# A change to a kernel

A Trainium2 kernel in raw Bass. Each change is traced through the code before it is run; then its result is given, and at the end why.

## The inputs

The reference program's inputs, by name, type and shape:

~~~text
L0_attn_x: float32 [32, 256, 128]
L0_attn_w_qkv: float32 [384, 128]
L0_attn_w_out: float32 [128, 128]
L0_attn_b_out: float32 [128]
L0_attn_random_features: float32 [64, 8]
L0_ffn_wqkv: float32 [2, 128, 1536]
L0_ffn_q_scale: float32 [2, 64]
L0_ffn_k_scale: float32 [2, 64]
L0_ffn_wo: float32 [2, 512, 128]
L0_ffn_ln_g: float32 [2, 128]
L0_ffn_ln_b: float32 [2, 128]
L0_ffn_w1: float32 [2, 128, 682]
L0_ffn_b1: float32 [2, 682]
L0_ffn_w2: float32 [2, 341, 128]
L0_ffn_b2: float32 [2, 128]
~~~

## The kernel

This version passes the check below. Parts that the changes do not touch are left out, as marked.

~~~python
from contextlib import ExitStack
import numpy as np
import concourse.bass as bass
from concourse import mybir
F32 = mybir.dt.float32
BF16 = mybir.dt.bfloat16
ALU = mybir.AluOpType
ACT = mybir.ActivationFunctionType
AX = mybir.AxisListType
P = 128
TPB = 2
ROWS = 257
HEADS_A, DIM_A, FEAT = 16, 8, 64
GH = 8
HEADS, DH, WIN = 8, 64, 64
UH = 4
EPS_LN, EPS_A = 1e-5, 1e-6
MASKED = -2.0 ** 100
def rotary_tables(tokens):
    half = np.arange(0, DH, 2, dtype=np.float32)
    inv = (1.0 / np.power(np.float32(10000.0), half / np.float32(DH))).astype(np.float32)
# ... lines 22 to 24 left out
    base = (half + np.float32(0.4 * DH)) / np.float32(1.4 * DH)
# ... lines 26 to 28 left out
    sign = np.concatenate([-np.ones(DH // 2), np.ones(DH // 2)])[None, :]
    tabs = [np.cos(fr) * sc * 8.0, sign * np.sin(fr) * sc * 8.0, np.cos(fr) / sc, sign * np.sin(fr) / sc]
    out = np.stack(tabs).astype(np.float32)
    return np.ascontiguousarray(out.reshape(4, tokens // P, P, DH).transpose(2, 0, 1, 3).reshape(P, -1))
def window_masks():
# ... lines 34 to 36 left out
    before = np.where(i > j, MASKED, 0.0)
# ... lines 38 to 40 left out
    both = [np.concatenate([first, odd], 0), np.concatenate([even, odd], 0)]
    return np.ascontiguousarray(np.stack([np.tile(m, (1, UH)) for m in both], 1).astype(np.float32).reshape(P, -1))
# ... lines 43 to 51 left out
def build(nc, x, w_qkv, w_out, b_out, rf, wqkv, q_scale, k_scale, wo, ln_g, ln_b, w1, b1, w2, b2, out,
          upto=5):
    B, N, D = x.shape
    assert N == TPB * P and D == P
    L, _, QKV = wqkv.shape
    INNER = QKV // 3
# ... lines 58 to 67 left out
    with ExitStack() as ctx:
        def sb(name, shape, dt=F32):
            return ctx.enter_context(nc.sbuf_tensor(name, shape, dt))
        def sem(name):
            return ctx.enter_context(nc.semaphore(name))
        x1_d = nc.dram_tensor("x1_d", [B, N, D], F32, kind="Internal").ap()
        y_d = [nc.dram_tensor(f"y{n}_d", [B, ROWS, D], F32, kind="Internal").ap() for n in range(2 * L)]
        ident = sb("ident", [P, P])
        ident_b = sb("ident_b", [P, P], BF16)
        zrow = sb("zrow", [B, D])
        half_neg = sb("half_neg", [P, 16])
        tabs = sb("tabs", [P, 4, TPB, DH])
        masks_f = sb("masks_f", [P, TPB, UH * P])
        masks = sb("masks", [P, TPB, UH * P], BF16)
# ... lines 82 to 87 left out
        bout = sb("bout", [P, D])
        wqkv_s = sb("wqkv_s", [P, L, QKV])
        wo_s = sb("wo_s", [P, L, INNER // P, D])
        w1_s = sb("w1_s", [P, L, 2 * HID])
        w2_s = sb("w2_s", [P, L, HC, D])
        scales = sb("scales", [P, 2 * L, 2, DH])
        ltab = sb("ltab", [P, L, 4, TPB, DH])
        lngb = sb("lngb", [P, L, 2])
        b1_s = sb("b1_s", [P, L, 2, HC])
        b2_s = sb("b2_s", [P, L, D])
        pairs = [ctx.enter_context(nc.psum_tensor(f"banks{2 * n}", [P, 1024], F32)) for n in range(4)]
        psA = [pairs[n][:, :] for n in range(4)]
        bank = [pairs[n // 2][:, 512 * (n % 2):512 * (n % 2) + 512] for n in range(8)]
# ... lines 101 to 106 left out
        set_done = sem("set_done")
# ... lines 108 to 110 left out
        def load(eng, dst, src):
            eng.dma_start(dst, src).then_inc(w_in, 16)
            n_w[0] += 16
        def load_late(eng, dst, src):
            eng.dma_start(dst, src).then_inc(late_in, 16)
            n_late[0] += 16
        block = ctx.enter_context(nc.Block())
        def setup_sync(sp):
# ... lines 119 to 128 left out
            load(sp, bout[:, :], b_out.rearrange("(a d) -> a d", a=1).broadcast_to([P, D]))
        def late_loads(sp, part):
            if part == 0:
# ... lines 132 to 135 left out
                load_late(sp, wqkv_s[:], wqkv.rearrange("l p n -> p l n"))
# ... lines 137 to 139 left out
            if part % 2 == 1:
                load_late(sp, wo_s[:, l], wo[l].rearrange("(c p) d -> p c d", p=P))
# ... lines 142 to 147 left out
            else:
# ... lines 149 to 151 left out
                load_late(sp, b2_s[:, l, :], b2[l:l + 1, :].broadcast_to([P, D]))
                for s, src in enumerate((q_scale, k_scale)):
                    load_late(sp, scales[:, 2 * l + s, 0, :], src[l:l + 1, :].broadcast_to([P, DH]))
                    load_late(sp, scales[:, 2 * l + s, 1, 0:DH // 2],
                              src[l:l + 1, DH // 2:DH].broadcast_to([P, DH // 2]))
                    load_late(sp, scales[:, 2 * l + s, 1, DH // 2:DH],
                              src[l:l + 1, 0:DH // 2].broadcast_to([P, DH // 2]))
        def setup_gpsimd(pool):
            nc.gpsimd.memset(ident[:], 0.0).then_inc(set_c, 1)
            pool.wait_ge(set_c, 1)
            nc.gpsimd.affine_select(out=ident[:], in_=ident[:], compare_op=ALU.not_equal, fill=1.0, base=0,
                                    pattern=[[-1, P]], channel_multiplier=1).then_inc(set_c, 1)
            nc.gpsimd.memset(half_neg[:], -0.5).then_inc(set_c, 1)
        def setup_vector(dve):
            nc.vector.memset(zrow[:], 0.0)
# ... lines 167 to 174 stand in the diff
            nc.vector.tensor_scalar(rfa[:], rfb[:], FEAT ** -0.5, None, ALU.mult)
# ... lines 176 to 182 stand in the diff
            nc.vector.tensor_copy(masks[:], masks_f[:]).then_inc(set_done, 1)
            for l in range(L):
                for a in range(4):
                    s = scales[:, 2 * l + a // 2, a % 2, :].unsqueeze(1).broadcast_to([P, TPB, DH])
                    nc.vector.tensor_tensor(ltab[:, l, a], tabs[:, a], s, ALU.mult).then_inc(set_done, 1)
        def late_done(eng):
            eng.wait_ge(set_done, N_LATE)
            eng.wait_ge(late_in, n_late[0])
# ... lines 191 to 195 left out
        def setup_done(eng):
            eng.wait_ge(set_done, N_SET)
            eng.wait_ge(set_c, 3)
            eng.wait_ge(w_in, n_w[0])
# ... lines 200 to 204 left out
        xa = sa("xa", [P, 2, TPB, D])
# ... lines 206 to 209 left out
        a_xn = sa("a_xn", [P, TPB, D])
# ... lines 211 to 219 left out
        a_y = sa("a_y", [P, TPB, D])
        xr = sa("xr", [P, 2, TPB, D])
        a_y2 = sa("a_y2", [P, TPB, D])
# ... lines 223 to 227 left out
        a_x1 = sa("a_x1", [P, 2, TPB, D])
        a_yo = sa("a_yo", [P, 2, TPB, D])
        A = {k: sem("A_" + k) for k in (
            "x_in0", "x_in1", "st", "mv", "ve", "rs", "xn", "xT_ps", "xT", "qk_ps", "v_ps", "sq", "v", "ss_ps",
            "ss", "nrm", "kf_ps", "kf", "qf_ps", "qf", "kv_ps", "kv", "o_ps", "rd", "o", "oT_ps", "oT", "w_ps",
            "y", "xr_in0", "xr_in1", "kvT_ps", "kvT", "rs_xn", "mv2", "mv3", "st2", "ve2", "rs2", "yn", "x1", "st3", "ve3", "rs3", "yo", "out0", "out1")}
        only_a.close()
        FT = 2 * TPB
        f_h = sb("f_h", [P, 2, FT, D])
        f_y = sb("f_y", [P, 2, FT, D])
        f_x1 = sb("f_x1", [P, 2, FT, D])
# ... lines 239 to 242 left out
        f_xn = sb("f_xn", [P, FT, D])
# ... lines 244 to 246 left out
        f_yb = sb("f_yb", [P, 2, FT, D])
        f_yn = sb("f_yn", [P, 2, FT, D])
# ... lines 249 to 252 left out
        f_ln = sb("f_ln", [P, FT, D])
        f_o = sb("f_o", [P, 2, FT, D])
        hs = sb("hs", [P, 2, TPB, D])
        yt = sb("yt", [P, 2, TPB, D])
        hT = sb("hT", [P, TPB, P])
        qraw = sb("qraw", [P, TPB, INNER])
        sq = sb("sq", [P, 2 * INNER])
        ss = sb("ss", [P, 2 * TPB, 2 * HEADS])
        rr = sb("rr", [P, 2 * TPB, 2 * HEADS])
        m1k = sb("m1k", [P, INNER])
        m2k = sb("m2k", [P, INNER])
        ka = sb("ka", [P, INNER])
        m1q = sb("m1q", [P, INNER])
        m2q = sb("m2q", [P, INNER])
        qrot = sb("qrot", [P, TPB, INNER])
# ... lines 268 to 287 stand in the diff
        def until(eng, s, v):
            if isinstance(v, int) and v <= 0:
                return
            eng.wait_ge(s, v)
        def apart(eng):
            eng.sem_inc(passed, 1)
        def inv_std(pool, ve, rs, mv, stats_ready, v, ve_sem, rs_sem):
            until(pool, stats_ready, v)
            apart(pool)
            nc.gpsimd.tensor_scalar(ve, mv, EPS_LN, None, ALU.add).then_inc(ve_sem, 1)
            pool.wait_ge(ve_sem, v)
            nc.gpsimd.tensor_tensor(rs, ve, half_neg[:, 0:ve.shape[-1]], ALU.pow).then_inc(rs_sem, 1)
        def stats(dve, src, st, mv, tiles, st_sem, v, mv_sem):
# ... lines 301 to 303 left out
            apart(dve)
# ... lines 305 to 307 left out
        def normal(dst, src, mv, rs, t):
            return nc.vector.tensor_scalar(dst[:, t, :], src[:, t, :], mv[:, t, 0:1], rs[:, t:t + 1],
                                           ALU.subtract, ALU.mult)
        class Stages:
            def __init__(self, i):
                def held(d):
                    return not isinstance(i, int) or 0 <= i - d < B
                self.load, self.pre, self.ahead = held(-3), held(-2), held(-1)
                self.now, self.behind, self.tail, self.last = held(0), held(1), held(2), held(3)
        def steps(eng, step, between=None):
            parts = {0: 0, 1: 1, 2: 2, B - 1: 3, B: 4}
            def one(i, odd=True):
                step(i, Stages(i), odd=odd)
                if between and isinstance(i, int) and i in parts:
# ... lines 322 to 324 left out
            with eng.Fori(5, B - 4, 2) as i:
                one(i)
                one(i + 1, odd=False)
            for i in range(B - 3, B + 3):
                one(i)
        def par_of(i, odd):
            return i % 2 if isinstance(i, int) else int(odd)
        def a_sync(sp, i, on, odd=True):
# ... lines 333 to 352 left out
        def a_pool(pool, i, on, odd=True):
            p = par_of(i, odd)
            k = i - 2
            if on.tail:
                inv_std(pool, a_ve2[:], a_rs2[:], a_mv2[:, :, 1], A["mv2"], k + 1, A["ve2"], A["rs2"])
                pool.wait_ge(A["yn"], k + 1)
                pool.wait_ge(A[f"xr_in{p}"], 16 * half_count(k))
                until(pool, A[f"out{p}"], 32 * (half_count(k) - 1))
                nc.gpsimd.tensor_tensor(a_x1[:, p], a_y2[:], xr[:, p], ALU.add).then_inc(A["x1"], 1)
            if on.pre:
                inv_std(pool, a_ve[:], a_rs[:], a_mv[:, :, 1], A["mv"], i + 3, A["ve"], A["rs"])
            if on.tail:
                inv_std(pool, a_ve3[:], a_rs3[:], a_mv3[:, :, 1], A["mv3"], k + 1, A["ve3"], A["rs3"])
        def a_act(act, i, on, odd=True):
            p = par_of(i, odd)
            n = i - 1
            if on.now:
                act.wait_ge(A["qk_ps"], i + 1)
                nc.scalar.activation(a_sq[:], bank[4][:], ACT.Square)
                nc.scalar.copy(qkT[:, p].rearrange("p a n -> p (a n)"), bank[4][:]).then_inc(A["sq"], 1)
            if on.behind:
                act.wait_ge(A["qf_ps"], n + 1)
                until(act, A["o_ps"], n)
                for g in range(2):
                    nc.scalar.activation(qf[:, 4 * g:4 * g + 4].rearrange("p j n -> p (j n)"), psA[g], ACT.Exp
                                         ).then_inc(A["qf"], 1)
            if on.now:
# ... lines 380 to 382 left out
                act.wait_ge(A["v_ps"], i + 1)
                until(act, A["kvT_ps"], i - 1)
                for t in range(TPB):
                    e = nc.scalar.copy(vaug[:, p, t, :, 0, :],
                                       bank[7][:, N + t * P:N + (t + 1) * P].rearrange("p (j e) -> p j e", e=16))
                e.then_inc(A["v"], 1)
            if on.ahead:
                act.wait_ge(A["xT_ps"], i + 2)
                nc.scalar.copy(a_xT[:], bank[6][:, 0:N]).then_inc(A["xT"], 1)
            if on.now:
# ... lines 393 to 395 left out
                for g in range(2):
                    nc.scalar.activation(kf[:, :, 512 * g:512 * g + 512].rearrange("p t (c n) -> p c t n", c=2),
                                         psA[g].rearrange("p (c t n) -> p c t n", c=2, t=TPB), ACT.Exp
                                         ).then_inc(A["kf"], 1)
        def a_pe(pe, i, on, odd=True):
# ... lines 401 to 418 left out
            if on.now:
                pe.wait_ge(A["sq"], i + 1)
                nc.tensor.matmul(bank[4][:], hones[:], a_sq[:], start=True, stop=True).then_inc(A["ss_ps"], 1)
            if on.tail:
# ... lines 423 to 426 left out
                m.then_inc(A["w_ps"], 1)
# ... lines 428 to 439 left out
            if on.now:
# ... lines 441 to 445 left out
                m.then_inc(A["v_ps"], 1)
# ... lines 447 to 468 left out
            if on.behind:
# ... lines 470 to 480 left out
                m.then_inc(A["o_ps"], 1)
        def a_dve(dve, i, on, odd=True):
# ... lines 483 to 485 left out
            if on.tail:
                dve.wait_ge(A["o_ps"], k + 1)
                nc.vector.tensor_scalar(a_rd[:], bank[7][:, N:2 * N], EPS_A, None, ALU.add).then_inc(A["rd"], 1)
                dve.wait_ge(A["rd"], 2 * k + 1)
                nc.vector.reciprocal(a_rr[:], a_rd[:]).then_inc(A["rd"], 1)
                dve.wait_ge(A["rd"], 2 * k + 2)
                until(dve, A["w_ps"], k)
                nc.vector.tensor_tensor(a_oT[:], bank[7][:, 0:N], a_rr[:], ALU.mult).then_inc(A["o"], 1)
# ... lines 494 to 502 left out
            if on.last:
                l = i - 3
                dve.wait_ge(A["rs3"], l + 1)
                until(dve, A[f"out{1 - p}"], 32 * (half_count(l) - 1))
# ... lines 507 to 509 left out
            if on.tail:
                dve.wait_ge(A["w_ps"], k + 1)
                nc.vector.tensor_tensor(a_y[:], bank[7][:, 0:N].rearrange("p (t d) -> p t d", d=D),
                                        bout[:].unsqueeze(1).broadcast_to([P, TPB, D]), ALU.add).then_inc(A["y"], 1)
                dve.wait_ge(A["y"], k + 1)
                stats(dve, a_y, a_st2, a_mv2, TPB, A["st2"], 2 * (k + 1), A["mv2"])
            if on.behind:
# ... lines 517 to 520 left out
                until(dve, A["o_ps"], n)
# ... lines 522 to 528 left out
            if on.tail:
# ... lines 530 to 533 left out
                j.then_inc(A["yn"], 1)
            if on.pre:
                dve.wait_ge(A[f"x_in{p}"], 16 * half_count(i + 2))
                until(dve, A["rs"], i + 2)
                stats(dve, xa[:, p], a_st, a_mv, TPB, A["st"], 2 * (i + 3), A["mv"])
            if on.tail:
                dve.wait_ge(A["x1"], k + 1)
                stats(dve, a_x1[:, p], a_st3, a_mv3, TPB, A["st3"], 2 * (k + 1), A["mv3"])
        def half_count(n):
            return n // 2 + 1
# ... lines 544 to 549 stand in the diff
                self.n = l * B + self.b
                self.x = 2 * self.n + self.t
                self.l = l
# ... lines 553 to 564 stand in the diff
                until(sp, T["hT_ps"], 2 * n - 2)
                for c, row in ((0, 1), (1, 0)):
                    sp.dma_start(hs[:, q, :, 64 * c:64 * c + 64],
                                 y_d[2 * l][bass.ds(b, 1), row:row + N, 64 * c:64 * c + 64].rearrange(
                                     "b (t p) d -> p (b t) d", p=P)).then_inc(T[f"h_in{q}"], 16)
            def load_y(b, q):
                until(sp, T["yn"], 2 * (l * B + b) - 2)
                sp.dma_start(yt[:, q], y_d[2 * l][bass.ds(b, 1), 1:ROWS, :].rearrange(
                    "b (t p) d -> p (b t) d", p=P)).then_inc(T[f"y_in{q}"], 16)
            def store(b, q):
                sp.wait_ge(T["yn"], 2 * (l * B + b) + 2)
                sp.dma_start(y_d[2 * l + 1][bass.ds(b, 1), 1:ROWS, :].rearrange("b (t p) d -> p (b t) d", p=P),
                             yn[:, q]).then_inc(T[f"out{q}"], 16)
            def early_values(X):
# ... lines 579 to 597 stand in the diff
                    return
                r = 2 * X.p + X.t
                pool.wait_ge(T["ss"], X.x + 1)
# ... lines 601 to 640 stand in the diff
                act.wait_ge(T["nb"], X.x + 1)
                until(act, T[("pe_ps", "po_ps")[e]], X.x)
                for j in range(UH):
# ... lines 644 to 717 stand in the diff
                dve.wait_ge(T["rr"], X.x + 1)
                dve.wait_ge(T["ka"], X.x + 1)
                until(dve, T["kT_ps"], X.x - 1)
                nc.vector.tensor_tensor(krot[:, X.t, :].rearrange("p (h d) -> p h d", d=DH),
# ... lines 722 to 867 stand in the diff
                for c in range(UH):
                    for w in range(2):
                        for e in range(2):
                            r = 64 * e
                            own = kT[r:r + 64, X.p, c, 1 - X.t, :]
                            q = qT[r:r + 64, X.t, c, 64 * w:64 * w + 64]
                            o = bank[e][64 * w:64 * w + 64, c * P:(c + 1) * P]
                            if w == 1:
                                m = nc.tensor.matmul(o, q, own, start=False, stop=True, skip_group_check=True)
                                if c == UH - 1 and e == 1:
                                    m.then_inc(T["s_ps"], 1)
                            elif X.t == 0:
                                nc.tensor.matmul(o[:, 0:64], q, own[:, 0:64], start=False, stop=True,
                                                 skip_group_check=True)
# ... lines 882 to 900 stand in the diff
            with eng.Fori(4, B - 2, 2) as i:
                step(i, 0)
                step(i + 1, 1)
            for i in range(B - 2, B + 2):
                step(i, i % 2)
        def halves(eng, l, slot):
            def step(i, p):
                for s in range(2):
                    slot(eng, l, i, p, s)
            return step
        M = B // 2
        A_BANK = (4, 5, 1)
        FIRST, REST = range(2), range(2, HC)
        def f_sync(sp, l, i, odd=False, load_next=True):
# ... lines 915 to 917 left out
            if not isinstance(m, int):
                apart(sp)
            until(sp, G["yb"], 1 * (m - 1))
            if not isinstance(m, int):
                apart(sp)
# ... lines 923 to 931 left out
            if l == L - 1 and isinstance(i, int) and i < 2:
# ... lines 933 to 939 left out
        def f_in_count(l, i):
            return 96 * (M // 2 * l) + 96 * half_count(i)
        def f_store(sp, l, i, odd=False):
            p = par_of(i, odd)
            m = l * M + i
            src, ready = (f_o, "o") if l == L - 1 else (f_yn, "yn")
# ... lines 946 to 954 left out
            if l == L - 1 and not (isinstance(i, int) and i + 2 >= M):
                f_x1_in(sp, i + 2, odd)
        def f_pool(pool, l, i, odd=False):
            p = par_of(i, odd)
            m = l * M + i
            inv_std(pool, f_ve[:], f_rs[:], f_mv[:, :, 1], G["mv"], m + 1, G["ve"], G["rs"])
        def f_pool_bias(pool, l, i, odd=False):
            p = par_of(i, odd)
            m = l * M + i
            until(pool, G["yn"], m - 1)
            nc.gpsimd.tensor_tensor(f_yb[:, p], f_y[:, p], b2_s[:, l, :].unsqueeze(1).broadcast_to([P, FT, D]),
                                    ALU.add).then_inc(G["yb"], 1)
        def f_pool_end(pool, l, i, odd=False):
            if l == L - 1:
# ... lines 969 to 971 left out
                pool.wait_ge(G[f"x1_in{p}"], 32 * half_count(i))
                until(pool, G[f"out{p}"], 32 * (M // 2 * l) + 32 * (half_count(i) - 1))
                nc.gpsimd.tensor_tensor(f_o[:, p], f_ln[:], f_x1[:, p], ALU.add).then_inc(G["o"], 1)
# ... lines 975 to 996 left out
        def f_dve_turned(dve, l, i, odd=False):
# ... lines 998 to 1001 left out
            nc.vector.tensor_scalar(f_hT[:, p, :], bank[0][:], lngb[:, l, 0:1], lngb[:, l, 1:2], ALU.mult, ALU.add
                                    ).then_inc(G["hT"], 1)
        def f_dve_gate(dve, l, i, chunks, odd=False):
            p = par_of(i, odd)
            m = l * M + i
            until(dve, G["w_ps"], m - 1)
            for c in chunks:
# ... lines 1009 to 1011 left out
                nc.vector.scalar_tensor_tensor(out=f_u[0:w, p, c, :], in0=bank[A_BANK[c]][0:w, :],
                                               scalar=b1_s[0:w, l, 0, c:c + 1], in1=f_g[0:w, c, :],
                                               op0=ALU.add, op1=ALU.mult).then_inc(G["u"], 1)
        def f_dve_out(dve, l, i, odd=False):
# ... lines 1016 to 1018 left out
            dve.wait_ge(G["w_ps"], m + 1)
            if l < L - 1:
                until(dve, G[f"out{p}"], 32 * (half_count(i) - 1) + 32 * (M // 2 * l))
            elif isinstance(i, int) and i < 2:
                until(dve, G[f"out{p}"], 32 * (M // 2 * l))
            nc.vector.tensor_tensor(f_yn[:, p].rearrange("p t d -> p (t d)"), f_yb[:, p].rearrange("p t d -> p (t d)"),
                                    bank[6 + p][:], ALU.add).then_inc(G["yn"], 1)
            if l == L - 1:
                dve.wait_ge(G["yn"], m + 1)
# ... lines 1028 to 1037 left out
        def f_pe_turn(pe, l, i, odd=False):
            m = l * M + i
            pe.wait_ge(G["xn"], m + 1)
            until(pe, G["hT"], m)
# ... lines 1042 to 1044 left out
        def f_pe_up(pe, l, i, chunks, odd=False):
            p = par_of(i, odd)
            m = l * M + i
            pe.wait_ge(G["hT"], m + 1)
# ... lines 1049 to 1057 left out
        def f_pe_down(pe, l, i, odd=False):
# ... lines 1059 to 1061 left out
            until(pe, G["yn"], m - 1)
# ... lines 1063 to 1066 left out
            j.then_inc(G["w_ps"], 1)
# ... lines 1068 to 1080 left out
        def phase(eng, k):
            eng.wait_ge(phase_end, k)
        @block.sync
        def _(sp):
            setup_sync(sp)
            steps(sp, lambda *a, **k: a_sync(sp, *a, **k), lambda part: late_loads(sp, part))
            for p in range(2):
                sp.wait_ge(A[f"out{p}"], 16 * B)
            sp.wait_ge(zero_out, 16 * 2 * L)
            sp.sem_inc(phase_end, 1)
            for l in range(L):
                phase(sp, 2 * l + 1)
                t_steps(sp, lambda i, p: t_sync(sp, l, i, p))
                for p in range(2):
                    sp.wait_ge(T[f"out{p}"], 8 * B * (l + 1))
# ... lines 1096 to 1170 left out
~~~

## The check

Each version is built for the chip and then run in the instruction-level simulator with its race detector on. The run must end, and the outputs must be finite and agree with the reference within bounds. A version can fail by a data race, a semaphore race, a deadlock, NaN or inf, wrong values, a read of memory that it has not written, or a refusal by the build. The simulator fills memory that was never written with NaN and refuses most reads of bytes that still belong to an earlier tile.

## Change 1, to the kernel above

~~~diff
--- before.py
+++ after.py
@@ -167,8 +167,6 @@
             nc.vector.memset(rfb[:], 0.0).then_inc(set_id, 1)
             nc.vector.memset(kvb[:], 0.0).then_inc(set_done, 1)
             nc.vector.memset(vaug[:], 1.0).then_inc(set_done, 1)
-            nc.vector.memset(vt[:], 1.0).then_inc(set_done, 1)
-            nc.vector.memset(ve[:], 1.0).then_inc(set_done, 1)
             dve.wait_ge(set_c, 2)
             nc.vector.tensor_copy(ident_b[:], ident[:]).then_inc(set_done, 1)
             dve.wait_ge(w_in, n_w[0])
@@ -176,7 +174,7 @@
             for c in range(4):
                 dve.wait_ge(set_ps, c + 1)
                 nc.vector.tensor_copy(wT[:, c, :], bank[c][:, 0:P]).then_inc(set_done, 1)
-        N_SET = 4 + 1 + 4
+        N_SET = 2 + 1 + 4
         N_LATE = N_SET + 1 + 4 * L
         def setup_late(dve):
             dve.wait_ge(late_in, n_late[0])
@@ -268,20 +266,21 @@
         krot = sb("krot", [P, TPB, INNER])
         qT = sb("qT", [P, TPB, 4, P])
         kT = sb("kT", [P, 2, 4, TPB, P])
-        vt = sb("vt", [P, 2, TPB, HEADS, DH + 1])
-        ve = sb("ve", [P, 2, HEADS, DH + 1])
+        vt = sb("vt", [P, 2, TPB, HEADS, DH])
+        ve = sb("ve", [P, 2, HEADS, DH])
         mx = sb("mx", [P, 2 * UH])
         nb = sb("nb", [P, TPB, 2 * UH])
         pr = sb("pr", [P, 2, UH, P])
         pT = sb("pT", [P, 2, UH, P])
+        ls = sb("ls", [P, 2, UH])
         rl = sb("rl", [P, 2, UH])
-        ot = sb("ot", [P, TPB, INNER])
         oT = sb("oT", [P, TPB, 4, P])
         yn = sb("yn", [P, 2, TPB, D])
         T = {k: sem("T_" + k) for k in (
             "h_in0", "h_in1", "y_in0", "y_in1", "ve0", "ve1", "hT_ps", "hT", "q_ps", "k_ps", "v_ps", "q", "qs", "ks", "v",
             "ss", "ssm", "rr", "qm", "qrot", "km", "ka", "krot", "qT_ps", "qT", "kT_ps", "kT", "s_ps", "mx", "nb",
-            "pe", "po", "pe_ps", "po_ps", "pTe", "pTo", "o_ps", "rl", "o", "oT_ps", "oT", "w_ps", "yn", "out0", "out1")}
+            "pe", "po", "le", "lo", "ne", "no", "pe_ps", "po_ps", "pTe", "pTo", "o_ps", "oT", "w_ps", "yn",
+            "out0", "out1")}
         G = {k: sem("F_" + k) for k in (
             "in0", "in1", "x1_in0", "x1_in1", "st", "mv", "ve", "rs", "xn", "hT_ps", "hT", "g_ps", "a_ps", "g", "u", "yb", "w_ps", "yn",
             "st2", "mv2", "ve2", "rs2", "ln", "o", "out0", "out1")}
@@ -544,6 +543,7 @@
         class Tile:
             def __init__(self, l, i, p, s, lag):
                 back, self.t = divmod(s - lag, 2)
+                self.end = 2 * B * (l + 1)
                 self.b = i + back
                 self.live = not isinstance(i, int) or 0 <= self.b < B
                 self.p = (p + back) % 2
@@ -553,12 +553,16 @@
         def swapped(on, src, dst, l, a, t):
             s4 = src.rearrange("p (h c d) -> p h c d", c=2, d=DH // 2)[:, :, ::-1, :]
             d4 = dst.rearrange("p (h c d) -> p h c d", c=2, d=DH // 2)
-            sin = ltab[:, l, a + 1, t, :].rearrange("p (c d) -> p c d", c=2).unsqueeze(1).broadcast_to([P, HEADS, 2, DH // 2])
+            sin = ltab[:, l, a + 1, t, :].rearrange("p (c d) -> p c d", c=2).unsqueeze(1).broadcast_to(
+                [P, HEADS, 2, DH // 2])
             return on.tensor_tensor(d4, s4, sin, ALU.mult)
         def straight(on, src, dst, l, a, t):
             cos = ltab[:, l, a, t, :].unsqueeze(1).broadcast_to([P, HEADS, DH])
             return on.tensor_tensor(dst.rearrange("p (h d) -> p h d", d=DH), src.rearrange("p (h d) -> p h d", d=DH),
                                     cos, ALU.mult)
+        def passed_tile(eng, s, X, d):
+            v = X.x + d + 1
+            until(eng, s, min(v, X.end) if isinstance(v, int) else v)
         def t_sync(sp, l, i, p):
             def load_h(b, q):
                 n = l * B + b
@@ -579,19 +583,20 @@
                 if not X.live:
                     return
                 sp.wait_ge(T["v"], X.x + 1)
-                until(sp, T["o_ps"], 4 * X.n - 4)
+                apart(sp)
+                until(sp, T["o_ps"], 2 * X.n - 2)
                 r = 64 * (1 - X.t)
                 sp.dma_start(ve[r:r + 64, X.p], vt[r:r + 64, X.p, X.t]).then_inc(T[f"ve{X.p}"], 16)
             def held(b):
                 return not isinstance(i, int) or 0 <= b < B
             if held(i + 1):
                 load_h(i + 1, 1 - p)
-            early_values(Tile(l, i, p, 0, 1))
+            early_values(Tile(l, i, p, 0, 2))
+            early_values(Tile(l, i, p, 1, 2))
             if held(i):
                 load_y(i, p)
             if held(i - 2):
                 store(i - 2, p)
-            early_values(Tile(l, i, p, 1, 1))
         def t_pool(pool, l, i, p, s):
             def power(X):
                 if not X.live:
@@ -601,40 +606,75 @@
                 apart(pool)
                 nc.gpsimd.tensor_scalar(ss[:, r, :], ss[:, r, :], 1e-24, None, ALU.max).then_inc(T["ssm"], 1)
                 pool.wait_ge(T["ssm"], X.x + 1)
-                until(pool, T["po"], X.x - 3)
+                until(pool, T["pe"], X.x - 3)
                 nc.gpsimd.tensor_tensor(rr[:, r, :], ss[:, r, :], half_neg[:], ALU.pow).then_inc(T["rr"], 1)
-            def rotate_q(X):
+            def turned_parts(X):
                 if not X.live:
                     return
                 pool.wait_ge(T["q"], X.x + 1)
                 until(pool, T["qrot"], X.x)
-                swapped(nc.gpsimd, qraw[:, X.t, :], m2q[:], l, 0, X.t)
-                straight(nc.gpsimd, qraw[:, X.t, :], m1q[:], l, 0, X.t).then_inc(T["qm"], 1)
+                straight(nc.gpsimd, qraw[:, X.t, :], m1q[:], l, 0, X.t)
+                swapped(nc.gpsimd, qraw[:, X.t, :], m2q[:], l, 0, X.t).then_inc(T["qm"], 1)
+            def add_q(X):
+                if not X.live:
+                    return
                 pool.wait_ge(T["qm"], X.x + 1)
                 until(pool, T["qT_ps"], X.x - 1)
                 nc.gpsimd.tensor_tensor(qrot[:, X.t, :], m1q[:], m2q[:], ALU.add).then_inc(T["qrot"], 1)
+            add_q(Tile(l, i, p, s, 1))
             power(Tile(l, i, p, s, 1))
-            rotate_q(Tile(l, i, p, s, 0))
+            turned_parts(Tile(l, i, p, s, 0))
+        def q_bank(X):
+            return bank[7 - X.t]
+        def k_bank(X):
+            return bank[6 + X.t]
+        def v_bank(X):
+            return bank[6 + X.t]
         def t_act(act, l, i, p, s):
+            def squares_k(X):
+                if not X.live:
+                    return
+                act.wait_ge(T["km"], X.x + 1)
+                until(act, T["ss"], X.x)
+                nc.scalar.activation(sq[:, INNER:], k_bank(X)[:], ACT.Square).then_inc(T["ks"], 1)
             def turned_h(X):
                 if not X.live:
                     return
                 act.wait_ge(T["hT_ps"], X.x + 1)
                 until(act, T["v_ps"], X.x - 1)
                 nc.scalar.copy(hT[:, X.t, :], bank[5][:, 0:P]).then_inc(T["hT"], 1)
-            def turned_o(X):
-                if not X.live:
-                    return
-                act.wait_ge(T["oT_ps"], X.x + 1)
+            def values(X):
+                if not X.live:
+                    return
+                act.wait_ge(T["v_ps"], X.x + 1)
+                until(act, T["o_ps"], X.x - 2)
+                nc.scalar.copy(vt[:, X.p, X.t].rearrange("p h d -> p (h d)"), v_bank(X)[:]).then_inc(T["v"], 1)
+            def weighed(X):
+                if not X.live:
+                    return
+                act.wait_ge(T["o_ps"], X.x + 1)
                 until(act, T["w_ps"], X.x - 1)
-                nc.scalar.copy(oT[:, X.t].rearrange("p j n -> p (j n)"), turn_bank(s, 0)[:]).then_inc(T["oT"], 1)
-            def values(X):
-                if not X.live:
-                    return
-                act.wait_ge(T["v_ps"], X.x + 1)
-                until(act, T["o_ps"], 2 * X.x - 4)
-                nc.scalar.copy(vt[:, X.p, X.t, :, 0:DH],
-                               project_bank(s, 0)[:].rearrange("p (h d) -> p h d", d=DH)).then_inc(T["v"], 1)
+                nc.scalar.copy(oT[:, X.t].rearrange("p j n -> p (j n)"), bank[4][:]).then_inc(T["oT"], 1)
+            def turned_odd(X):
+                if not X.live:
+                    return
+                act.wait_ge(T["po_ps"], X.x + 1)
+                until(act, T["o_ps"], X.x)
+                nc.scalar.copy(pT[:, 1].rearrange("p j n -> p (j n)"), bank[2][:]).then_inc(T["pTo"], 1)
+            def queries(X):
+                if not X.live:
+                    return
+                act.wait_ge(T["q_ps"], X.x + 1)
+                until(act, T["ss"], X.x)
+                nc.scalar.activation(sq[:, 0:INNER], q_bank(X)[:], ACT.Square).then_inc(T["qs"], 1)
+                until(act, T["qm"], X.x - 1)
+                nc.scalar.copy(qraw[:, X.t, :], q_bank(X)[:]).then_inc(T["q"], 1)
+            def turned_q(X):
+                if not X.live:
+                    return
+                act.wait_ge(T["qT_ps"], X.x + 1)
+                until(act, T["s_ps"], X.x - 1)
+                nc.scalar.copy(qT[:, X.t].rearrange("p j n -> p (j n)"), bank[3][:]).then_inc(T["qT"], 1)
             def exps(X, e):
                 if not X.live:
                     return
@@ -644,74 +684,77 @@
                     h = 2 * j + e
                     a = nc.scalar.activation(pr[:, e, j, :], bank[e][:, j * P:(j + 1) * P], ACT.Exp,
                                              bias=nb[:, X.t, UH * e + j:UH * e + j + 1],
-                                             scale=rr[:, 2 * X.p + X.t, h:h + 1])
+                                             scale=rr[:, 2 * X.p + X.t, h:h + 1], accum_out=ls[:, e, j:j + 1])
                 a.then_inc(T[("pe", "po")[e]], 1)
-            def queries(X):
-                if not X.live:
-                    return
-                act.wait_ge(T["q_ps"], X.x + 1)
-                until(act, T["qrot"], X.x - 1)
-                nc.scalar.copy(qraw[:, X.t, :], project_bank(s, 2)[:]).then_inc(T["q"], 1)
-            def turned_q(X):
-                if not X.live:
-                    return
-                act.wait_ge(T["qT_ps"], X.x + 1)
-                until(act, T["s_ps"], X.x - 1)
-                nc.scalar.copy(qT[:, X.t].rearrange("p j n -> p (j n)"), turn_bank(s, 2)[:]).then_inc(T["qT"], 1)
-            def turned_odd(X):
-                if not X.live:
-                    return
-                act.wait_ge(T["po_ps"], X.x + 1)
-                until(act, T["o_ps"], 2 * X.x)
-                nc.scalar.copy(pT[:, 1].rearrange("p j n -> p (j n)"), turn_bank(s, 3)[:]).then_inc(T["pTo"], 1)
             def turned_k(X):
                 if not X.live:
                     return
                 act.wait_ge(T["kT_ps"], X.x + 1)
                 until(act, T["s_ps"], X.x - 2)
-                nc.scalar.copy(kT[:, X.p, :, 1 - X.t, :], turn_bank(s, 4)[:].rearrange("p (j n) -> p j n", n=P)
+                nc.scalar.copy(kT[:, X.p, :, 1 - X.t, :], bank[3][:].rearrange("p (j n) -> p j n", n=P)
                                ).then_inc(T["kT"], 1)
-            def squares(X):
-                if not X.live:
-                    return
-                until(act, T["ss"], X.x)
-                nc.scalar.activation(sq[:, 0:INNER], project_bank(s, 2)[:], ACT.Square).then_inc(T["qs"], 1)
-                act.wait_ge(T["km"], X.x + 1)
-                nc.scalar.activation(sq[:, INNER:], project_bank(s, 1)[:], ACT.Square).then_inc(T["ks"], 1)
+            squares_k(Tile(l, i, p, s, 1))
             turned_h(Tile(l, i, p, s, 0))
-            turned_o(Tile(l, i, p, s, 3))
-            values(Tile(l, i, p, s, 1))
-            exps(Tile(l, i, p, s, 2), 0)
-            exps(Tile(l, i, p, s, 2), 1)
+            values(Tile(l, i, p, s, 2))
+            weighed(Tile(l, i, p, s, 4))
+            turned_odd(Tile(l, i, p, s, 3))
             queries(Tile(l, i, p, s, 0))
             turned_q(Tile(l, i, p, s, 1))
-            turned_odd(Tile(l, i, p, s, 2))
+            exps(Tile(l, i, p, s, 2), 1)
+            exps(Tile(l, i, p, s, 2), 0)
             turned_k(Tile(l, i, p, s, 1))
-            squares(Tile(l, i, p, s, 0))
         def t_dve(dve, l, i, p, s):
-            def rotate_k(X):
+            def share(X, e):
+                if not X.live:
+                    return
+                dve.wait_ge(T[("pe", "po")[e]], X.x + 1)
+                until(dve, T[("ne", "no")[e]], X.x)
+                nc.vector.reciprocal(rl[:, e], ls[:, e]).then_inc(T[("le", "lo")[e]], 1)
+                dve.wait_ge(T[("le", "lo")[e]], X.x + 1)
+                nc.vector.tensor_tensor(pr[:, e], pr[:, e], rl[:, e].unsqueeze(2).broadcast_to([P, UH, P]), ALU.mult
+                                        ).then_inc(T[("ne", "no")[e]], 1)
+            def sums(X):
+                if not X.live:
+                    return
+                dve.wait_ge(T["qs"], X.x + 1)
+                dve.wait_ge(T["ks"], X.x + 1)
+                until(dve, T["rr"], X.x - 3)
+                nc.vector.tensor_reduce(ss[:, 2 * X.p + X.t, :], sq[:].rearrange("p (h d) -> p h d", d=DH), AX.X,
+                                        ALU.add).then_inc(T["ss"], 1)
+            def peak(X):
+                if not X.live:
+                    return
+                dve.wait_ge(T["s_ps"], X.x + 1)
+                until(dve, T["nb"], X.x)
+                nc.vector.tensor_reduce(mx[:], psA[0].rearrange("p (j k) -> p j k", k=P), AX.X, ALU.max
+                                        ).then_inc(T["mx"], 1)
+            def add_k(X):
+                if not X.live:
+                    return
+                dve.wait_ge(T["km"], X.x + 1)
+                until(dve, T["krot"], X.x)
+                nc.vector.tensor_tensor(ka[:], m1k[:], m2k[:], ALU.add).then_inc(T["ka"], 1)
+            def minus_peak(X):
+                if not X.live:
+                    return
+                dve.wait_ge(T["mx"], X.x + 1)
+                until(dve, T["pe"], X.x - 1)
+                nc.vector.scalar_tensor_tensor(
+                    out=nb[:, X.t].rearrange("p (e j) -> p e j", e=2), in0=mx[:].rearrange("p (e j) -> p e j", e=2),
+                    scalar=-1.0, in1=rr[:, 2 * X.p + X.t, 0:HEADS].rearrange("p (j e) -> p e j", e=2),
+                    op0=ALU.mult, op1=ALU.mult).then_inc(T["nb"], 1)
+            def turned_even(X):
+                if not X.live:
+                    return
+                dve.wait_ge(T["pe_ps"], X.x + 1)
+                until(dve, T["o_ps"], X.x)
+                nc.vector.tensor_copy(pT[:, 0].rearrange("p j n -> p (j n)"), bank[2][:]).then_inc(T["pTe"], 1)
+            def swapped_k(X):
                 if not X.live:
                     return
                 dve.wait_ge(T["k_ps"], X.x + 1)
                 until(dve, T["ka"], X.x)
-                straight(nc.vector, project_bank(s, 1), m1k[:], l, 2, X.t)
-                swapped(nc.vector, project_bank(s, 1), m2k[:], l, 2, X.t).then_inc(T["km"], 1)
-            def residual(X):
-                if not X.live:
-                    return
-                if X.t == 0:
-                    dve.wait_ge(T[f"y_in{X.p}"], 16 * half_count(X.n))
-                    until(dve, T[f"out{X.p}"], 16 * (half_count(X.n) - 1))
-                dve.wait_ge(T["w_ps"], X.x + 1)
-                nc.vector.tensor_tensor(yn[:, X.p, X.t, :], yt[:, X.p, X.t, :], bank[4][:, 0:D], ALU.add
-                                        ).then_inc(T["yn"], 1)
-            def turned_even(X):
-                if not X.live:
-                    return
-                dve.wait_ge(T["pe_ps"], X.x + 1)
-                until(dve, T["o_ps"], 2 * X.x - 1)
-                nc.vector.tensor_copy(pT[:, 0].rearrange("p j n -> p (j n)"), turn_bank(s, 1)[:]
-                                      ).then_inc(T["pTe"], 1)
+                swapped(nc.vector, k_bank(X), m2k[:], l, 2, X.t)
             def norm_k(X):
                 if not X.live:
                     return
@@ -722,146 +765,58 @@
                                         ka[:].rearrange("p (h d) -> p h d", d=DH),
                                         rr[:, 2 * X.p + X.t, HEADS:].unsqueeze(2).broadcast_to([P, HEADS, DH]),
                                         ALU.mult).then_inc(T["krot"], 1)
-            def add_k(X):
-                if not X.live:
-                    return
-                dve.wait_ge(T["km"], X.x + 1)
-                until(dve, T["krot"], X.x)
-                nc.vector.tensor_tensor(ka[:], m1k[:], m2k[:], ALU.add).then_inc(T["ka"], 1)
-            def divide(X):
-                if not X.live:
-                    return
-                o = psA[2].rearrange("p (e n) -> p e n", e=2)[:, :, 0:UH * (DH + 1)].rearrange(
-                    "p e (j d) -> p e j d", d=DH + 1)
-                dve.wait_ge(T["o_ps"], 2 * X.x + 2)
-                until(dve, T["o"], X.x)
-                nc.vector.reciprocal(rl[:], o[:, :, :, DH]).then_inc(T["rl"], 1)
-                dve.wait_ge(T["rl"], X.x + 1)
-                until(dve, T["oT_ps"], X.x - 1)
-                nc.vector.tensor_tensor(ot[:, X.t].rearrange("p (j e d) -> p e j d", e=2, d=DH), o[:, :, :, 0:DH],
-                                        rl[:].unsqueeze(3).broadcast_to([P, 2, UH, DH]), ALU.mult
-                                        ).then_inc(T["o"], 1)
-            def sums(X):
-                if not X.live:
-                    return
-                dve.wait_ge(T["qs"], X.x + 1)
-                dve.wait_ge(T["ks"], X.x + 1)
-                until(dve, T["rr"], X.x - 3)
-                nc.vector.tensor_reduce(ss[:, 2 * X.p + X.t, :], sq[:].rearrange("p (h d) -> p h d", d=DH), AX.X,
-                                        ALU.add).then_inc(T["ss"], 1)
-            def peak(X):
-                if not X.live:
-                    return
-                dve.wait_ge(T["s_ps"], X.x + 1)
-                until(dve, T["nb"], X.x)
-                nc.vector.tensor_reduce(mx[:], psA[0].rearrange("p (j k) -> p j k", k=P), AX.X, ALU.max
-                                        ).then_inc(T["mx"], 1)
-                dve.wait_ge(T["mx"], X.x + 1)
-                until(dve, T["po"], X.x - 1)
-                nc.vector.scalar_tensor_tensor(
-                    out=nb[:, X.t].rearrange("p (e j) -> p e j", e=2), in0=mx[:].rearrange("p (e j) -> p e j", e=2),
-                    scalar=-1.0, in1=rr[:, 2 * X.p + X.t, 0:HEADS].rearrange("p (j e) -> p e j", e=2),
-                    op0=ALU.mult, op1=ALU.mult).then_inc(T["nb"], 1)
-            rotate_k(Tile(l, i, p, s, 0))
-            residual(Tile(l, i, p, s, 3))
-            turned_even(Tile(l, i, p, s, 2))
+            def residual(X):
+                if not X.live:
+                    return
+                if X.t == 0:
+                    dve.wait_ge(T[f"y_in{X.p}"], 16 * half_count(X.n))
+                    until(dve, T[f"out{X.p}"], 16 * (half_count(X.n) - 1))
+                dve.wait_ge(T["w_ps"], X.x + 1)
+                nc.vector.tensor_tensor(yn[:, X.p, X.t, :], yt[:, X.p, X.t, :], bank[5][:, 0:D], ALU.add
+                                        ).then_inc(T["yn"], 1)
+            def straight_k(X):
+                if not X.live:
+                    return
+                straight(nc.vector, k_bank(X), m1k[:], l, 2, X.t).then_inc(T["km"], 1)
+            share(Tile(l, i, p, s, 3), 0)
+            sums(Tile(l, i, p, s, 1))
+            peak(Tile(l, i, p, s, 2))
+            add_k(Tile(l, i, p, s, 1))
+            minus_peak(Tile(l, i, p, s, 2))
+            turned_even(Tile(l, i, p, s, 3))
+            swapped_k(Tile(l, i, p, s, 0))
             norm_k(Tile(l, i, p, s, 1))
-            add_k(Tile(l, i, p, s, 0))
-            divide(Tile(l, i, p, s, 2))
-            sums(Tile(l, i, p, s, 0))
-            peak(Tile(l, i, p, s, 1))
-        def turn_bank(s, k):
-            return bank[2 + (s + k) % 2]
-        def project_bank(s, k):
-            return bank[6 + (s + k) % 2]
+            share(Tile(l, i, p, s, 2), 1)
+            residual(Tile(l, i, p, s, 4))
+            straight_k(Tile(l, i, p, s, 0))
         def t_pe(pe, l, i, p, s):
             def turn(src, b, into):
                 for j in range(4):
                     m = nc.tensor.transpose(b[:, j * P:(j + 1) * P], src[:, j * P:(j + 1) * P], ident[:])
                 m.then_inc(into, 1)
-            def turn_o(X):
-                if not X.live:
-                    return
-                pe.wait_ge(T["o"], X.x + 1)
-                turn(ot[:, X.t], turn_bank(s, 0), T["oT_ps"])
+            def project_v(X):
+                if not X.live:
+                    return
+                passed_tile(pe, T["q"], X, 1)
+                nc.tensor.matmul(v_bank(X)[:], hT[:, X.t, :], wqkv_s[:, l, 2 * INNER:],
+                                 start=True, stop=True).then_inc(T["v_ps"], 1)
             def turn_h(X):
                 if not X.live:
                     return
                 pe.wait_ge(T[f"h_in{X.p}"], 32 * half_count(X.n))
-                until(pe, T["o"], X.x - 2)
+                until(pe, T["yn"], X.x - 4)
                 nc.tensor.transpose(bank[5][:, 0:P], hs[:, X.p, X.t, :], ident[:]).then_inc(T["hT_ps"], 1)
-            def project_v(X):
-                if not X.live:
-                    return
-                pe.wait_ge(T["ks"], X.x + 1)
-                nc.tensor.matmul(project_bank(s, 0)[:], hT[:, X.t, :], wqkv_s[:, l, 2 * INNER:],
-                                 start=True, stop=True).then_inc(T["v_ps"], 1)
-            def project_k(X):
-                if not X.live:
-                    return
-                pe.wait_ge(T["hT"], X.x + 1)
-                until(pe, T["qs"], X.x)
-                nc.tensor.matmul(project_bank(s, 1)[:], hT[:, X.t, :], wqkv_s[:, l, INNER:2 * INNER],
-                                 start=True, stop=True).then_inc(T["k_ps"], 1)
-            def out_project(X):
-                if not X.live:
-                    return
-                pe.wait_ge(T["oT"], X.x + 1)
-                for c in range(4):
-                    m = nc.tensor.matmul(bank[4][:, 0:D], oT[:, X.t, c, :], wo_s[:, l, c, :],
-                                         start=(c == 0), stop=(c == 3))
-                m.then_inc(T["w_ps"], 1)
-            def turn_even(X):
-                if not X.live:
-                    return
-                pe.wait_ge(T["pe"], X.x + 1)
-                turn(pr[:, 0].rearrange("p j n -> p (j n)"), turn_bank(s, 1), T["pe_ps"])
-            def project_q(X):
-                if not X.live:
-                    return
-                until(pe, T["v"], X.x)
-                nc.tensor.matmul(project_bank(s, 2)[:], hT[:, X.t, :], wqkv_s[:, l, 0:INNER],
-                                 start=True, stop=True).then_inc(T["q_ps"], 1)
-            def turn_q(X):
-                if not X.live:
-                    return
-                pe.wait_ge(T["qrot"], X.x + 1)
-                until(pe, T["oT"], X.x - 1)
-                turn(qrot[:, X.t], turn_bank(s, 2), T["qT_ps"])
             def turn_odd(X):
                 if not X.live:
                     return
-                pe.wait_ge(T["po"], X.x + 1)
-                pe.wait_ge(T["pTe"], X.x + 1)
-                turn(pr[:, 1].rearrange("p j n -> p (j n)"), turn_bank(s, 3), T["po_ps"])
-            def weigh(X, e):
-                if not X.live:
-                    return
-                pe.wait_ge(T[("pTe", "pTo")[e]], X.x + 1)
-                if e == 0:
-                    until(pe, T["yn"], X.x)
-                    if X.t == 1:
-                        pe.wait_ge(T[f"ve{X.p}"], 32 * half_count(X.n))
-                for j in range(UH):
-                    h = 2 * j + e
-                    o = bank[4 + e][:, j * (DH + 1):(j + 1) * (DH + 1)]
-                    early = vt[:, X.p, 0, h, :] if X.t == 0 else ve[:, X.p, h, :]
-                    nc.tensor.matmul(o[0:64], pT[:, e, j, 0:64], early, start=True, stop=True)
-                    m = nc.tensor.matmul(o[64:128], pT[:, e, j, 64:128], vt[:, X.p, X.t, h, :],
-                                         start=True, stop=True)
-                m.then_inc(T["o_ps"], 1)
-            def turn_k(X):
-                if not X.live:
-                    return
-                pe.wait_ge(T["krot"], X.x + 1)
-                pe.wait_ge(T["qT"], X.x + 1)
-                turn(krot[:, X.t], turn_bank(s, 4), T["kT_ps"])
+                pe.wait_ge(T["no"], X.x + 1)
+                until(pe, T["pTe"], X.x)
+                turn(pr[:, 1].rearrange("p j n -> p (j n)"), bank[2], T["po_ps"])
             def scores(X):
                 if not X.live:
                     return
                 pe.wait_ge(T["kT"], X.x + 1)
                 until(pe, T["pe"], X.x)
-                until(pe, T["po"], X.x)
                 for e in range(2):
                     nc.tensor.matmul(bank[e][:], ident_b[:], masks[:, X.t, :], start=True, stop=False,
                                      skip_group_check=True)
@@ -882,19 +837,73 @@
                             else:
                                 both = kT[r:r + 64, X.p, c, :, :].rearrange("p t (w k) -> p (t w) k", k=64)[:, 0:4:3, :]
                                 nc.tensor.matmul(o, q, both, start=False, stop=True, skip_group_check=True)
-            turn_o(Tile(l, i, p, s, 3))
+            def project_q(X):
+                if not X.live:
+                    return
+                pe.wait_ge(T["hT"], X.x + 1)
+                until(pe, T["ks"], X.x)
+                nc.tensor.matmul(q_bank(X)[:], hT[:, X.t, :], wqkv_s[:, l, 0:INNER],
+                                 start=True, stop=True).then_inc(T["q_ps"], 1)
+            def turn_q(X):
+                if not X.live:
+                    return
+                pe.wait_ge(T["qrot"], X.x + 1)
+                until(pe, T["kT"], X.x)
+                turn(qrot[:, X.t], bank[3], T["qT_ps"])
+            def turn_even(X):
+                if not X.live:
+                    return
+                pe.wait_ge(T["ne"], X.x + 1)
+                pe.wait_ge(T["pTo"], X.x + 1)
+                turn(pr[:, 0].rearrange("p j n -> p (j n)"), bank[2], T["pe_ps"])
+            def project_k(X):
+                if not X.live:
+                    return
+                until(pe, T["v"], X.x - 1)
+                nc.tensor.matmul(k_bank(X)[:], hT[:, X.t, :], wqkv_s[:, l, INNER:2 * INNER],
+                                 start=True, stop=True).then_inc(T["k_ps"], 1)
+            def out_project(X):
+                if not X.live:
+                    return
+                pe.wait_ge(T["oT"], X.x + 1)
+                passed_tile(pe, T["hT"], X, 4)
+                for c in range(4):
+                    m = nc.tensor.matmul(bank[5][:, 0:D], oT[:, X.t, c, :], wo_s[:, l, c, :],
+                                         start=(c == 0), stop=(c == 3))
+                m.then_inc(T["w_ps"], 1)
+            def weigh(X):
+                if not X.live:
+                    return
+                pe.wait_ge(T["pTe"], X.x + 1)
+                until(pe, T["oT"], X.x)
+                if X.t == 1:
+                    pe.wait_ge(T[f"ve{X.p}"], 32 * half_count(X.n))
+                for j in range(UH):
+                    for w in range(2):
+                        for e in range(2):
+                            h = 2 * j + e
+                            early = vt[:, X.p, 0, h, :] if X.t == 0 else ve[:, X.p, h, :]
+                            m = nc.tensor.matmul(bank[4][64 * e:64 * e + 64, j * P + 64 * w:j * P + 64 * w + 64],
+                                                 vt[:, X.p, X.t, h, :] if w else early,
+                                                 pT[:, e, j, 64 * w:64 * w + 64], start=True, stop=True)
+                m.then_inc(T["o_ps"], 1)
+            def turn_k(X):
+                if not X.live:
+                    return
+                pe.wait_ge(T["krot"], X.x + 1)
+                pe.wait_ge(T["qT"], X.x + 1)
+                turn(krot[:, X.t], bank[3], T["kT_ps"])
+            project_v(Tile(l, i, p, s, 2))
             turn_h(Tile(l, i, p, s, 0))
-            project_v(Tile(l, i, p, s, 1))
-            project_k(Tile(l, i, p, s, 0))
-            out_project(Tile(l, i, p, s, 3))
-            turn_even(Tile(l, i, p, s, 2))
+            turn_odd(Tile(l, i, p, s, 3))
+            scores(Tile(l, i, p, s, 2))
             project_q(Tile(l, i, p, s, 0))
             turn_q(Tile(l, i, p, s, 1))
-            turn_odd(Tile(l, i, p, s, 2))
-            weigh(Tile(l, i, p, s, 2), 0)
+            turn_even(Tile(l, i, p, s, 3))
+            project_k(Tile(l, i, p, s, 0))
+            out_project(Tile(l, i, p, s, 4))
+            weigh(Tile(l, i, p, s, 3))
             turn_k(Tile(l, i, p, s, 1))
-            weigh(Tile(l, i, p, s, 2), 1)
-            scores(Tile(l, i, p, s, 1))
         def t_steps(eng, step):
             for i in range(-1, 4):
                 step(i, i % 2)
~~~

### Trace

1. Hunks in order.
- Setup: memsets of `vt`, `ve` go; `N_SET` 9 to 7.
- Buffers: `vt`, `ve` lose the ones column; `ls` added; `ot` removed; semaphores `le, lo, ne, no` replace `rl, o, oT_ps`.
- `Tile.end`, `passed_tile` added.
- `t_sync`: `early_values` at lag 2, `o_ps` target `2*n-2`.
- `t_pool`: `rotate_q` split; `power` waits on `pe`.
- `t_act`: banks by `X.t` (q 7−t, k and v 6+t); `accum_out=ls`; new order.
- `t_dve`: `share` normalises `pr` in place; `rotate_k` split.
- `t_pe`: bank 2 holds p turns, bank 3 q/k turns, bank 4 `weigh`, bank 5 `turn_h` and `out_project`; one `o_ps` per tile.

2. Setup count. `set_done` increments left: `kvb`, `vaug`, `ident_b`, four `wT` copies = 7, equal to `N_SET`. `vt` is now written whole by `values`. `ve` gets rows 64:128 from t=0 and 0:64 from t=1, before the `32 * half_count(X.n)` wait in `weigh`.

3. Numbering. Slot σ = 2i+s (l=0); lag L handles x = σ−L. Lag 4 ends at b=B−1 for i=B+1, the last trip. At i=4, lag 4 gives b=2, and at i=B−3 lag 0 is live, so the `Fori` range holds only live tiles.

4. Banks 6/7. Slot σ, parity u: v(σ−2) to 6+u, q(σ) to 7−u, k(σ) to 6+u.
- v overwrites q(σ−1): `passed_tile(pe, T["q"], X, 1)` gives q≥σ, the copy of σ−1. The Square before it increments only `qs`, but the ACT queue is in order.
- q overwrites k(σ−1): ks≥σ; `squares_k` waited km≥σ, covering both DVE reads.
- k overwrites v(σ−2): `until(pe, T["v"], X.x - 1)` = v≥σ−1, which fits.
- Last tiles: x=2B−1 is clamped to q≥2B, which is reachable. v(2B−1) at σ=2B+1 goes to bank 7, which held k(2B−1); no q(2B) exists to bring a `ks` wait. PE's slot 2B `turn_k(2B−1)` waited krot≥2B, which follows rr, ss and ks of that tile. Ordered.

5. Bank 5. `turn_h(σ)` waits yn≥σ−4, the residual of tile σ−5 that read the previous slot's output. `out_project(σ−4)` waits hT≥σ+1, clamped to `X.end`. Late tiles have no `turn_h`: x=2B−3 at σ=2B+1 overwrites the output of 2B−4, read by `residual(2B−4)` in DVE slot 2B. Its printed waits are oT≥2B−2 and hT≥2B. Does any chain carry yn≥2B−3 to PE first?
- PE slot 2B+1: `project_v(2B−1)` q≥2B; `turn_odd(2B−2)` no≥2B−1 and pTe≥2B−2; `scores(2B−1)`; `turn_even(2B−2)` ne≥2B−1.
- ne≥2B−1 comes from `share(2B−2, 0)`, first in DVE slot 2B+1, after `residual` of slot 2B on the DVE queue. In general `turn_even(σ−3)` precedes `out_project` and waits on DVE slot σ. That orders x=2B−3 (σ=2B+1) and x=2B−2 (σ=2B+2, `turn_even(2B−1)` live).

6. The last tile, x=2B−1, σ=2B+3. It overwrites the output of 2B−2, read by `residual(2B−2)` in DVE slot 2B+2. In PE slot 2B+3 lags 0 to 3 give tiles ≥2B, all dead; only `out_project` runs. Waits: `pe.wait_ge(T["oT"], X.x + 1)` = oT≥2B, and hT≥2B, long met.
- oT≥2B: ACT `weighed(2B−1)` waits o_ps≥2B and w_ps≥2B−2, both PE's.
- o_ps 2B: `weigh(2B−1)` in PE slot 2B+2 waits pTe≥2B, from DVE `turned_even(2B−1)` in slot 2B+2.
- DVE slot 2B+2 order: `share(2B−1,0)`, `turned_even(2B−1)`, then `residual(2B−2)`. The latest DVE event PE knows precedes that residual.
- So the matmul into `bank[5][:, 0:D]` with `start=True` for tile 2B−1 and the read `bank[5][:, 0:D]` in `residual(2B−2)` have no semaphore chain between them. `yn` is waited on PE only in `turn_h`; the old `until(pe, T["yn"], X.x)` left with `weigh(X, e)`. The Trainium skill, "PSUM — Partial Sum Buffer", states that a TensorE write and a VectorE read of one bank and quadrant must be kept apart by semaphore. This is an unordered write after read, present in every layer.

7. Bank 2. `turn_odd(x)` waits pTe≥x; `turn_even(x)` waits pTo≥x+1. Slot σ chain: PE `turn_odd`, ACT `turned_odd`, PE `turn_even`, DVE `turned_even`, PE `weigh`. Each overwrite follows its reader.

8. Bank 3. `turn_q(x)` waits kT≥x, `turn_k(x)` qT≥x+1. Bank 4: `weigh(x)` waits oT≥x. The four matmuls per j are single `start=True, stop=True` groups on disjoint regions, output 64 partitions at 0 or 64, lhsT [128,64]; legal.

9. Banks 0/1. `scores(x)` waits pe≥x; e=0 is now the later exp, so it also covers po. `peak` reads before the exps through nb. Fits.

10. `pr`, `ls`. `exps(x,e)` waits `pe_ps`/`po_ps`≥x; those turns waited ne/no≥x, which follow the reciprocal of `ls`. The increment rides on the last accumulating activation; whether the builder attaches it after the accumulator write is not printed. Whether `accum_out` restarts per instruction, the Trainium skill does not say.

11. `swapped_k` carries no increment; `straight_k` later increments km on the same queue and writes `m1k` after the ka≥x wait. `sq`: `queries(σ)` waits ss≥σ; `sums(σ−1)` needs ks≥σ from the head of ACT slot σ. No cycle.

12. Deadlock in slot σ. DVE `peak(σ−2)` needs `scores`, behind PE `turn_h` (yn, previous slot) and `turn_odd` (no, previous slot). ACT `weighed(σ−4)` uses the previous slot's `weigh`. ACT `queries` needs `project_q`, which needs hT and ks from earlier in ACT's slot. DVE `norm_k(σ−1)` needs rr from Pool `power`, after `add_q`, whose qT_ps≥σ−2 is old. `residual` needs `out_project`, reachable. No cycle appears.

13. Sync. `early_values(b=i−1)` waits v≥x+1; `load_h(i+1)` is issued before. Batch i−1, t=1 values come in slot 2i+1, needing `turn_h` of batch i, loaded the trip before. `load_y(i)` waits yn≥2i−2, reached in slot 2i+1. `o_ps≥2n−2` covers `weigh` of batch n−2, t=1 (count 2n−2). `values` waits o_ps≥x−2: for t=0 tile x−3 also reads... only `ve` and `vt[t=1]`, count x−2 covers it. The DMA read of `vt` from batch n−2 precedes that `weigh` through `ve{p}`.

14. Weighing. Steady-state waits hold and no deadlock shows. The certain fault is step 6: at the end of layer 0 the final `out_project` writes bank 5 with nothing ordering it after `residual(2B−2)`. The race detector should report that pair. A builder refusal of `accum_out` or wrong sums remain lesser possibilities. Forecast: a data race on PSUM bank 5.

Verdict before the run: it fails with a data race (chance of passing: 12 in 100).

### Result

The version failed with a data race.

~~~text
PsumBankConflict: PSUM bank conflict (core 0): PE WRITE(banks4) and the earlier DVE READ(banks4) both use PSUM bank 5, partitions 0-31, and nothing orders them: the earlier instruction is DVE instruction #1714 and engine PE is only synchronized with DVE instructions through #1713.
Prior Instruction I-5041 : DVE TensorTensor wait:S[T_w_ps]>=63 out=[dt.float32@yn_set+256:[[512, 128], [1, 128]]] in=[dt.float32@yt_set+256:[[512, 128], [1, 128]], dt.float32@banks4_set+512:[[1024, 128], [1, 128]]] op=AluOpType.add  update:S[T_yn]++1
Current Instruction I-8810 :  PE Matmult wait:S[T_hT]>=64 out=[dt.float32@banks4_set+512:[[1024, 128], [1, 128]]] in=[dt.float32@wo_s_set:[[1024, 128], [1, 128]], dt.float32@oT_set+512:[[1024, 128], [1, 128]]] start_tensor_calc=True stop_tensor_calc=False tile_size=(128, 128) tile_position=(0, 0) 
~~~

## Trying a fix

Step 6 found this fault. The read's `T_w_ps>=63` is `residual` of tile 62; the write's `T_hT>=64` is the clamped wait of tile 63's `out_project`. PE knows DVE only through #1713, before read #1714. `out_project` must itself wait for the previous tile's `yn`.

~~~diff
--- before.py
+++ after.py
@@ -868,4 +868,5 @@
                 pe.wait_ge(T["oT"], X.x + 1)
                 passed_tile(pe, T["hT"], X, 4)
+                until(pe, T["yn"], X.x)
                 for c in range(4):
                     m = nc.tensor.matmul(bank[5][:, 0:D], oT[:, X.t, c, :], wo_s[:, l, c, :],
~~~

Waiting for `yn` at `X.x` counts the residual of tile `X.x - 1`, so the last write to bank 5 follows its read in each layer. That residual stands in the preceding DVE slot and needs only PE work of the preceding slot, so no cycle arises. One engine makes the `yn` increments in order. What remains is a fault hidden in later phases or layers, or wrong sums; a pass is likely. Chance of passing: 85 in 100.

The patched version passed the check.

The run confirms the cure in the simulator; the patched version was not run on a chip. By the code, the added order binds at the last tile of each layer; for the others `turn_even`'s `ne` wait already implied it. The forecast's "needs only PE work of the preceding slot" is false: `residual` also waits for `y_in` and `out` when `X.t == 0`, without a cycle.

## Why change 1 failed

The rule that decides is from the Trainium skill, "PSUM — Partial Sum Buffer": a TensorE write and a VectorE read of one bank and quadrant must not run at once, so a semaphore chain must order them; where they overlap, the hardware raises a collision error and the read can be wrong. Here the write also replaces the very columns that the read takes. Before the change, `weigh(X, 0)` carried that wait, for bank 4. A chip is exposed when DVE lags far enough, for example on its `y_in` or `out` waits (not run).

The trace in hindsight. Steps 5 and 6 decided it.



The failing run reached the end of layer 0, so the build accepted `accum_out`. The patched version's pass settles step 10's doubt on `ls` for the simulator only.

Steps 4, 5, 9 and 11 leaned on queue order without quoting a page. Step 5 skipped tile 2B−4, which the same `ne` wait orders.

To carry over. When a stage of a software-pipelined kernel relies on another stage's wait to guard a buffer that it reuses, run the drain slots by hand. Stages that go dead take their waits with them; where no other chain then orders a write after the previous read, that write needs a wait of its own.
